# A change to a kernel

A Trainium2 kernel in raw Bass. Each change is traced through the code before it is run; then its result is given, and at the end why.

## The reference

~~~python
import numpy as np
import jax
import jax.numpy as jnp
def _softmax(x, axis=-1):
    return jax.nn.softmax(x, axis=axis)
def _gelu(x):
    return jax.nn.gelu(x, approximate=True)
def _silu(x):
    return jax.nn.silu(x)
def _sigmoid(x):
    return jax.nn.sigmoid(x)
def _layernorm(x, axis=-1, eps=1e-05):
    m = jnp.mean(x, axis=axis, keepdims=True)
    v = jnp.var(x, axis=axis, keepdims=True)
    return (x - m) / jnp.sqrt(v + eps)
def _scatter_add(tgt, idx, src, axis=0):
    return tgt.at[idx].add(src)
def _segment_sum(src, seg, n):
    return jax.ops.segment_sum(src, seg, n)
kernel_name = 'mk_rec_standalone_d1_rec_r8_c248be'
def setup_inputs(seed: int=0):
    np.random.seed(seed)
    _w = jnp.asarray
    def _rec_inputs():
        import jax
        import jax.numpy as jnp
        _rk = jax.random.key(seed)
        r_feature = -0.0002422 + 0.999987 * jax.random.normal(jax.random.fold_in(_rk, 1), (512, 200, 64), jnp.float32)
        return r_feature
    r_feature = _rec_inputs()
    def _L0_rec_setup():
        import jax, jax.numpy as jnp
        import numpy as np
        B, F, E = (256, 200, 64)
        key = jax.random.key(seed)
        k1, k2 = jax.random.split(key)
        feature = jax.random.normal(k1, (B, F, E), dtype=jnp.float32)
        weight = 0.01 * jax.random.normal(k2, (F, E, E), dtype=jnp.float32)
        return {'feature': feature, 'weight': weight}
    _L0_rec_all = _L0_rec_setup()
    _L0_rec_in = {k: v for k, v in _L0_rec_all.items() if k in ('weight',)}
    del _L0_rec_all
    return {'r_feature': r_feature, 'L0_rec_weight': _L0_rec_in['weight']}
def reference(r_feature, L0_rec_weight):
    import jax
    import jax.numpy as jnp
    def _L0_rec_ref(feature, weight):
        import jax, jax.numpy as jnp
        import numpy as np
        B, F, E = (256, 200, 64)
        bilinear = jnp.einsum('bie,ied->bid', feature, weight)
        out = jnp.einsum('bid,bjd->bij', bilinear, feature)
        return out
    y = _L0_rec_ref(r_feature, L0_rec_weight)
    return y
_drawn_inputs = setup_inputs
def setup_inputs(seed=0):
    import zlib
    import numpy as np
    out = dict(_drawn_inputs(seed))
    spreads = {}
    factors = {}
    for name, (base, spread) in spreads.items():
        noise = np.random.default_rng([zlib.crc32(name.encode()), seed]).standard_normal(out[name].shape)
        drawn = base * np.exp(spread * noise) if base else spread * noise
        out[name] = jnp.asarray(drawn.astype(out[name].dtype))
    for name, factor in factors.items():
        out[name] = (out[name] * factor).astype(out[name].dtype)
    return out
~~~

## The kernel

This version passes the check below.

~~~python
import concourse.bass as bass
from concourse import mybir
F32 = mybir.dt.float32
BATCH, FIELDS, EMB = 512, 200, 64
GROUPS = 4
HALVES = 2
QUADS = BATCH // GROUPS // 4
SLOTS_PER_HALF = 2 * QUADS
TOP, MID, TAIL = 128, 64, 8
TAIL_TILE = 32
LOW_ROWS, TOP_ROWS = range(TOP, FIELDS), range(0, TOP)
BANK = 512
BANK_PAIRS = 4
BANK_FIELDS = BANK // SLOTS_PER_HALF
MIX_UNIT = 2 * BANK_FIELDS
MIX_UNITS = {"low": -(-len(LOW_ROWS) // MIX_UNIT), "top": len(TOP_ROWS) // MIX_UNIT}
UNITS = {"mid": QUADS // 2, "tail": QUADS // 4, "top": QUADS}
SLOTS = 4
ROUNDS = {part: units // 2 // SLOTS for part, units in UNITS.items()}
DMAS = {"mid": 1, "tail": 4, "top": 1}
PARTS = ("mid", "tail", "top")
MIXES = sum(MIX_UNITS.values())
SCORES = sum(UNITS.values())
ENGINE_SCORES = SCORES // 2
SLOT_OUTS = 16 * sum(ROUNDS[p] * DMAS[p] for p in PARTS)
FREE = 1
W_PIECES = ((TOP, FIELDS), (0, TOP))
X_PIECES = 8
PIECE_QUADS = QUADS // X_PIECES
X_LOADS = 16 * X_PIECES
def scores_before(part):
    return sum(UNITS[p] for p in PARTS[:PARTS.index(part)])
def outs_before(part):
    return 16 * sum(ROUNDS[p] * DMAS[p] for p in PARTS[:PARTS.index(part)])
def mix_units(chunk):
    rows = LOW_ROWS if chunk == "low" else TOP_ROWS
    for u in range(MIX_UNITS[chunk]):
        first = rows[0] + u * MIX_UNIT
        yield u, first, min(MIX_UNIT, rows[-1] + 1 - first)
def engine_mixes(chunk, engine, before=None):
    units = MIX_UNITS[chunk] if before is None else before
    return sum(u % 2 == engine for u in range(units))
def group_mixes(engine):
    return engine_mixes("low", engine) + engine_mixes("top", engine)
def half_rows(h):
    return slice(h * EMB, (h + 1) * EMB)
def build(nc, x, weight, out_top, out_mid, out_tail):
    sb = lambda name, shape: nc.alloc_sbuf_tensor(name, shape, F32)
    w_sb = sb("w_sb", [128, FIELDS, EMB])
    x_sb = sb("x_sb", [128, 2, QUADS, FIELDS, 2])
    mixed = sb("mixed", [128, QUADS, TOP, 2])
    tile = sb("tile", [128, SLOTS, 2, HALVES, 2, FIELDS])
    psum = nc.alloc_psum_tensor("psum", [128, 2 * BANK_PAIRS, BANK], F32)
    sem = nc.alloc_semaphore
    w_loaded = [sem(f"w_loaded{n}") for n in range(len(W_PIECES))]
    x_loaded = sem("x_loaded")
    mix_ready = sem("mix_ready")
    score_ready = sem("score_ready")
    mix_copied = [sem("mix_act"), sem("mix_dve")]
    score_copied = [sem("score_act"), sem("score_dve")]
    slot_out = [sem(f"slot_out{s}") for s in range(SLOTS)]
    with nc.Block() as block:
        @block.sync
        def _(sp):
            def load_x(g, piece):
                a = piece * PIECE_QUADS
                sp.dma_start(x_sb[:, g % 2, a:a + PIECE_QUADS], x[g, :, a:a + PIECE_QUADS]).then_inc(x_loaded, 16)
            def load_w(n):
                a, b = W_PIECES[n]
                sp.dma_start(w_sb[:, a:b, :], weight[:, a:b, :]).then_inc(w_loaded[n], 16)
            def write_tile(g, part, t):
                s = t % SLOTS
                done = FREE + g * ENGINE_SCORES + scores_before(part) // 2 + t + 1
                sp.wait_ge(score_copied[0], done)
                sp.wait_ge(score_copied[1], done)
                if part == "tail":
                    for c in range(4):
                        last = TAIL_TILE * (c + 1)
                        sp.dma_start(out_tail[g, t, c], tile[last - TAIL:last, s]).then_inc(slot_out[s], 16)
                else:
                    out = out_top if part == "top" else out_mid
                    sp.dma_start(out[g, t], tile[:, s]).then_inc(slot_out[s], 16)
            for piece in range(X_PIECES):
                load_x(0, piece)
            for n in range(len(W_PIECES)):
                load_w(n)
            for g in range(GROUPS):
                written = 0
                for part in PARTS:
                    for t in range(UNITS[part] // 2):
                        write_tile(g, part, t)
                        written += 1
                        if written % 3 == 0 and written // 3 <= X_PIECES and g + 1 < GROUPS:
                            load_x(g + 1, written // 3 - 1)
            for s in range(SLOTS):
                sp.wait_ge(slot_out[s], GROUPS * SLOT_OUTS)
        @block.tensor
        def _(pe):
            def mix(g, buf, chunk):
                pe.wait_ge(w_loaded[0 if chunk == "low" else 1], 16)
                for u, first, fields in mix_units(chunk):
                    if u < BANK_PAIRS:
                        before = g * ENGINE_SCORES + (0 if chunk == "low" else scores_before("top") // 2)
                        pe.wait_ge(score_copied[u % 2], FREE + before)
                    else:
                        engine = u % 2
                        before = engine_mixes("low", engine) if chunk == "top" else 0
                        before += engine_mixes(chunk, engine, u - BANK_PAIRS + 1)
                        pe.wait_ge(mix_copied[engine], g * group_mixes(engine) + before)
                    for n in range(fields):
                        bank, r = u % BANK_PAIRS * 2 + n // BANK_FIELDS, n % BANK_FIELDS
                        for h in range(HALVES):
                            last = nc.tensor.matmul(
                                psum[half_rows(h), bank, r * SLOTS_PER_HALF:(r + 1) * SLOTS_PER_HALF],
                                w_sb[half_rows(h), first + n, :], x_sb[half_rows(h), buf, :, first + n, :],
                                start=True, stop=True)
                    last.then_inc(mix_ready, 1)
            def score(g, buf, part, matmuls):
                chunk = "top" if part == "top" else "low"
                for engine in range(2):
                    done = engine_mixes("low", engine) + (engine_mixes("top", engine) if chunk == "top" else 0)
                    pe.wait_ge(mix_copied[engine], g * group_mixes(engine) + done)
                for u in range(UNITS[part]):
                    if part == "tail" or u >= BANK_PAIRS:
                        done = (scores_before(part) + u - BANK_PAIRS) // 2 + 1
                        pe.wait_ge(score_copied[u % 2], FREE + g * ENGINE_SCORES + done)
                    for partition, piece, rows, quad, pair in matmuls(u):
                        for h in range(HALVES):
                            last = nc.tensor.matmul(
                                psum[partition:partition + len(rows), u % BANK_PAIRS * 2 + h,
                                     piece * FIELDS:(piece + 1) * FIELDS],
                                mixed[half_rows(h), quad, rows[0]:rows[-1] + 1, pair],
                                x_sb[half_rows(h), buf, quad, :, pair],
                                start=True, stop=True)
                    last.then_inc(score_ready, 1)
            def mid_matmuls(u):
                return [(pair * MID, a, range(MID), 2 * u + a, pair) for a in range(2) for pair in range(2)]
            def tail_matmuls(u):
                rows = range(MID + TAIL - TAIL_TILE, MID + TAIL)
                return [((2 * q + pair) * TAIL_TILE, a, rows, 4 * u + 2 * a + q, pair)
                        for a in range(2) for q in range(2) for pair in range(2)]
            def top_matmuls(u):
                return [(0, pair, range(TOP), u, pair) for pair in range(2)]
            for g in range(GROUPS):
                buf = g % 2
                pe.wait_ge(x_loaded, (g + 1) * X_LOADS)
                mix(g, buf, "low")
                score(g, buf, "mid", mid_matmuls)
                score(g, buf, "tail", tail_matmuls)
                mix(g, buf, "top")
                score(g, buf, "top", top_matmuls)
        def copies(eng, copy, engine):
            def copy_mix(g, chunk):
                for u, first, fields in mix_units(chunk):
                    if u % 2 != engine:
                        continue
                    ready = g * MIXES + (MIX_UNITS["low"] if chunk == "top" else 0) + u + 1
                    eng.wait_ge(mix_ready, ready)
                    bank = u % BANK_PAIRS * 2
                    i = first - (TOP if chunk == "low" else 0)
                    source = psum[:, bank:bank + 2, :].rearrange(
                        "p b (r q s) -> p q (b r) s", r=BANK_FIELDS, q=QUADS)
                    copy(mixed[:, :, i:i + fields, :], source[:, :, 0:fields, :]).then_inc(mix_copied[engine], 1)
            def copy_scores(g, part, k, slots_used=True):
                for s in range(SLOTS):
                    u = 2 * s + engine
                    ready = g * SCORES + scores_before(part) + k * (2 * SLOTS) + u + 1
                    eng.wait_ge(score_ready, ready)
                    if slots_used:
                        out = g * SLOT_OUTS + outs_before(part) + k * (16 * DMAS[part])
                        eng.wait_ge(slot_out[s], out)
                    bank = u % BANK_PAIRS * 2
                    copy(tile[:, s, engine].rearrange("p h a j -> p h (a j)"),
                         psum[:, bank:bank + 2, 0:2 * FIELDS]).then_inc(score_copied[engine], 1)
            def copy_rounds(g, part, first=0):
                with eng.Fori(first, ROUNDS[part]) as k:
                    copy_scores(g, part, k)
            def copy_rest(g):
                copy_scores(g, "tail", 0)
                copy_mix(g, "top")
                copy_rounds(g, "top")
            eng.sem_inc(score_copied[engine], FREE)
            copy_mix(0, "low")
            copy_scores(0, "mid", 0, slots_used=False)
            copy_rounds(0, "mid", first=1)
            copy_rest(0)
            with eng.Fori(1, GROUPS) as g:
                copy_mix(g, "low")
                copy_rounds(g, "mid")
                copy_rest(g)
        @block.scalar
        def _(act):
            copies(act, nc.scalar.copy, 0)
        @block.vector
        def _(dve):
            copies(dve, nc.vector.tensor_copy, 1)
def kernel(r_feature, L0_rec_weight):
    import numpy as np
    import concourse.bacc as bacc
    from concourse.bass_utils import run_bass_kernel_spmd
    x = np.asarray(r_feature).reshape(GROUPS, HALVES, QUADS, 2, FIELDS, EMB)
    x = np.ascontiguousarray(x.transpose(0, 1, 5, 2, 4, 3)).reshape(GROUPS, HALVES * EMB, QUADS, FIELDS, 2)
    w = np.asarray(L0_rec_weight).transpose(1, 0, 2)
    w = np.ascontiguousarray(np.concatenate([w, w], axis=0))
    nc = bacc.Bacc("TRN2", target_bir_lowering=False, num_devices=1)
    shapes = {
        "top": (GROUPS, QUADS // 2, TOP, 2, HALVES, 2, FIELDS),
        "mid": (GROUPS, QUADS // 4, 2 * MID, 2, HALVES, 2, FIELDS),
        "tail": (GROUPS, QUADS // 8, 4, TAIL, 2, HALVES, 2, FIELDS),
    }
    args = [nc.dram_tensor("x_dram", x.shape, F32, kind="ExternalInput").ap(),
            nc.dram_tensor("w_dram", w.shape, F32, kind="ExternalInput").ap()]
    args += [nc.dram_tensor(f"out_{n}_dram", s, F32, kind="ExternalOutput").ap() for n, s in
             ((n, shapes[n]) for n in ("top", "mid", "tail"))]
    build(nc, *args)
    r = run_bass_kernel_spmd(nc, [{"x_dram": x, "w_dram": w}], core_ids=[0]).results[0]
    top = r["out_top_dram"].transpose(0, 4, 1, 3, 5, 2, 6).reshape(GROUPS, HALVES, QUADS, 2, TOP, FIELDS)
    mid = r["out_mid_dram"].reshape(GROUPS, QUADS // 4, 2, MID, 2, HALVES, 2, FIELDS)
    mid = mid.transpose(0, 5, 1, 4, 6, 2, 3, 7).reshape(GROUPS, HALVES, QUADS, 2, MID, FIELDS)
    tail = r["out_tail_dram"].reshape(GROUPS, QUADS // 8, 2, 2, TAIL, 2, HALVES, 2, FIELDS)
    tail = tail.transpose(0, 6, 1, 5, 7, 2, 3, 4, 8).reshape(GROUPS, HALVES, QUADS, 2, TAIL, FIELDS)
    return np.concatenate([top, mid, tail], axis=4).reshape(BATCH, FIELDS, FIELDS)
~~~

## The check

Each version is built for the chip and then run in the instruction-level simulator with its race detector on. The run must end, and the outputs must be finite and agree with the reference within bounds. A version can fail by a data race, a semaphore race, a deadlock, NaN or inf, wrong values, a read of memory that it has not written, or a refusal by the build. The simulator fills memory that was never written with NaN and refuses most reads of bytes that still belong to an earlier tile.

## Change 1, to the kernel above

~~~diff
--- before.py
+++ after.py
@@ -2,192 +2,246 @@
 from concourse import mybir
 F32 = mybir.dt.float32
 BATCH, FIELDS, EMB = 512, 200, 64
-GROUPS = 4
-HALVES = 2
-QUADS = BATCH // GROUPS // 4
-SLOTS_PER_HALF = 2 * QUADS
-TOP, MID, TAIL = 128, 64, 8
-TAIL_TILE = 32
-LOW_ROWS, TOP_ROWS = range(TOP, FIELDS), range(0, TOP)
+GROUPS, SLOTS = 8, 64
+MAIN, REST = 96, 8
+TOP = MAIN + REST
+PIECES = 3
+PIECE = MAIN // PIECES
+MIX = [(16 * m, 8, 2) for m in range(5)] + [(80, 4, 2), (88, 4, 2), (MAIN, 4, 1)]
+MIXES = len(MIX)
+MADE = FIELDS // 2
 BANK = 512
 BANK_PAIRS = 4
-BANK_FIELDS = BANK // SLOTS_PER_HALF
-MIX_UNIT = 2 * BANK_FIELDS
-MIX_UNITS = {"low": -(-len(LOW_ROWS) // MIX_UNIT), "top": len(TOP_ROWS) // MIX_UNIT}
-UNITS = {"mid": QUADS // 2, "tail": QUADS // 4, "top": QUADS}
-SLOTS = 4
-ROUNDS = {part: units // 2 // SLOTS for part, units in UNITS.items()}
-DMAS = {"mid": 1, "tail": 4, "top": 1}
-PARTS = ("mid", "tail", "top")
-MIXES = sum(MIX_UNITS.values())
-SCORES = sum(UNITS.values())
-ENGINE_SCORES = SCORES // 2
-SLOT_OUTS = 16 * sum(ROUNDS[p] * DMAS[p] for p in PARTS)
-FREE = 1
-W_PIECES = ((TOP, FIELDS), (0, TOP))
-X_PIECES = 8
-PIECE_QUADS = QUADS // X_PIECES
-X_LOADS = 16 * X_PIECES
-def scores_before(part):
-    return sum(UNITS[p] for p in PARTS[:PARTS.index(part)])
-def outs_before(part):
-    return 16 * sum(ROUNDS[p] * DMAS[p] for p in PARTS[:PARTS.index(part)])
-def mix_units(chunk):
-    rows = LOW_ROWS if chunk == "low" else TOP_ROWS
-    for u in range(MIX_UNITS[chunk]):
-        first = rows[0] + u * MIX_UNIT
-        yield u, first, min(MIX_UNIT, rows[-1] + 1 - first)
-def engine_mixes(chunk, engine, before=None):
-    units = MIX_UNITS[chunk] if before is None else before
-    return sum(u % 2 == engine for u in range(units))
-def group_mixes(engine):
-    return engine_mixes("low", engine) + engine_mixes("top", engine)
+UNIT_SAMPLES = 2
+SCORES = SLOTS // UNIT_SAMPLES
+MIX_AFTER = (7, 9, 12, 14, 17, 20, 22, 24)
+UNITS = SCORES + MIXES
+STEPS = 8
+STEP_SLOTS = SLOTS // STEPS
+STEP_UNITS = STEP_SLOTS // UNIT_SAMPLES
+NEXT_STEPS_AFTER = {28: 0, 30: 1}
+STEPS_AFTER = {STEP_UNITS * n + 2: n + 2 for n in range(STEPS - 2)}
+EXPANSIONS = 3
+TILE_UNITS = 2
+TILES = SCORES // TILE_UNITS
+TILE_SLOTS = 4
 def half_rows(h):
     return slice(h * EMB, (h + 1) * EMB)
-def build(nc, x, weight, out_top, out_mid, out_tail):
+def position(m):
+    return sum(width * banks for _, width, banks in MIX[:m])
+def engine_of(u):
+    return 0 if u % 2 == 0 or u % 8 == 7 else 1
+def fields_by_position():
+    made = [[], []]
+    for first, width, banks in MIX:
+        if first == MAIN:
+            for h in range(2):
+                made[h] += range(first + h * width, first + (h + 1) * width)
+        else:
+            for bank in range(banks):
+                for h in range(2):
+                    a = h * TOP + first + bank * width
+                    made[h ^ bank] += range(a, a + width)
+    return [made[h] + made[1 - h] for h in range(2)]
+def order(g):
+    for u in range(SCORES):
+        yield "score", g, u
+        if u in MIX_AFTER and g + 1 < GROUPS:
+            yield "mix", g + 1, MIX_AFTER.index(u)
+def count_copies():
+    copies, number = [], {}
+    units = [("mix", 0, m) for m in range(MIXES)] + [unit for g in range(GROUPS) for unit in order(g)]
+    a = d = 0
+    for n, (kind, g, k) in enumerate(units):
+        engine = 0 if kind == "mix" else engine_of(k)
+        a, d = a + (engine == 0), d + (engine == 1)
+        copies.append((a, d))
+        number[kind, g, k] = n
+    return copies, number
+COPIES, NUMBER = count_copies()
+STRIDE = [COPIES[MIXES - 1 + UNITS][e] - COPIES[MIXES - 1][e] for e in range(2)]
+def build(nc, x, x_rest, weight, weight_rest, out, out_rest):
     sb = lambda name, shape: nc.alloc_sbuf_tensor(name, shape, F32)
-    w_sb = sb("w_sb", [128, FIELDS, EMB])
-    x_sb = sb("x_sb", [128, 2, QUADS, FIELDS, 2])
-    mixed = sb("mixed", [128, QUADS, TOP, 2])
-    tile = sb("tile", [128, SLOTS, 2, HALVES, 2, FIELDS])
+    w_sb = sb("w_sb", [128, TOP, EMB])
+    x_in = sb("x_in", [128, TOP, SLOTS])
+    x_now = sb("x_now", [128, SLOTS, TOP])
+    made = sb("made", [128, 2, SLOTS, MADE])
+    mixed = sb("mixed", [128, SLOTS, FIELDS])
+    tile = sb("tile", [128, TILE_SLOTS, 2, TILE_UNITS, UNIT_SAMPLES * FIELDS])
     psum = nc.alloc_psum_tensor("psum", [128, 2 * BANK_PAIRS, BANK], F32)
     sem = nc.alloc_semaphore
-    w_loaded = [sem(f"w_loaded{n}") for n in range(len(W_PIECES))]
-    x_loaded = sem("x_loaded")
-    mix_ready = sem("mix_ready")
-    score_ready = sem("score_ready")
-    mix_copied = [sem("mix_act"), sem("mix_dve")]
-    score_copied = [sem("score_act"), sem("score_dve")]
-    slot_out = [sem(f"slot_out{s}") for s in range(SLOTS)]
+    zeroed = sem("zeroed")
+    w_loaded = [sem(f"w_loaded{p}") for p in range(PIECES + 1)]
+    x_loaded = [sem(f"x_loaded{p}") for p in range(PIECES + 1)]
+    x_placed = sem("x_placed")
+    mixed_placed = sem("mixed_placed")
+    unit_ready = sem("unit_ready")
+    copied = [sem("copied_act"), sem("copied_dve")]
+    slot_out = [sem(f"slot_out{s}") for s in range(TILE_SLOTS)]
+    def piece_of(m):
+        return MIX[m][0] // PIECE
     with nc.Block() as block:
         @block.sync
         def _(sp):
-            def load_x(g, piece):
-                a = piece * PIECE_QUADS
-                sp.dma_start(x_sb[:, g % 2, a:a + PIECE_QUADS], x[g, :, a:a + PIECE_QUADS]).then_inc(x_loaded, 16)
-            def load_w(n):
-                a, b = W_PIECES[n]
-                sp.dma_start(w_sb[:, a:b, :], weight[:, a:b, :]).then_inc(w_loaded[n], 16)
-            def write_tile(g, part, t):
-                s = t % SLOTS
-                done = FREE + g * ENGINE_SCORES + scores_before(part) // 2 + t + 1
-                sp.wait_ge(score_copied[0], done)
-                sp.wait_ge(score_copied[1], done)
-                if part == "tail":
-                    for c in range(4):
-                        last = TAIL_TILE * (c + 1)
-                        sp.dma_start(out_tail[g, t, c], tile[last - TAIL:last, s]).then_inc(slot_out[s], 16)
+            def load_x(g, p):
+                if p < PIECES:
+                    fields = slice(p * PIECE, (p + 1) * PIECE)
+                    sp.dma_start(x_in[:, fields, :], x[g, :, fields, :]).then_inc(x_loaded[p], 16)
                 else:
-                    out = out_top if part == "top" else out_mid
-                    sp.dma_start(out[g, t], tile[:, s]).then_inc(slot_out[s], 16)
-            for piece in range(X_PIECES):
-                load_x(0, piece)
-            for n in range(len(W_PIECES)):
-                load_w(n)
+                    sp.dma_start(x_in[half_rows(0), MAIN:TOP, :], x_rest[g]).then_inc(x_loaded[p], 16)
+            def load_w(p):
+                if p < PIECES:
+                    fields = slice(p * PIECE, (p + 1) * PIECE)
+                    sp.dma_start(w_sb[:, fields, :], weight[:, fields, :]).then_inc(w_loaded[p], 16)
+                else:
+                    sp.dma_start(w_sb[half_rows(0), MAIN:TOP, :], weight_rest[:]).then_inc(w_loaded[p], 16)
+            for p in range(PIECES + 1):
+                load_x(0, p)
+                load_w(p)
             for g in range(GROUPS):
-                written = 0
-                for part in PARTS:
-                    for t in range(UNITS[part] // 2):
-                        write_tile(g, part, t)
-                        written += 1
-                        if written % 3 == 0 and written // 3 <= X_PIECES and g + 1 < GROUPS:
-                            load_x(g + 1, written // 3 - 1)
-            for s in range(SLOTS):
-                sp.wait_ge(slot_out[s], GROUPS * SLOT_OUTS)
+                for t in range(TILES):
+                    k = g * TILES + t
+                    s = k % TILE_SLOTS
+                    for u in range(TILE_UNITS * t, TILE_UNITS * (t + 1)):
+                        e = engine_of(u)
+                        sp.wait_ge(copied[e], COPIES[NUMBER["score", g, u]][e])
+                    sp.dma_start(out[g, t], tile[0:MAIN, s]).then_inc(slot_out[s], 16)
+                    sp.dma_start(out_rest[g, t], tile[MAIN:TOP, s, 0]).then_inc(slot_out[s], 16)
+                    if g + 1 < GROUPS and t == (3 if g == 0 else 0):
+                        sp.wait_ge(x_placed, STEPS * (g + 1))
+                        sp.wait_ge(unit_ready, NUMBER["mix", g, MIXES - 1] + 1)
+                        for p in range(PIECES + 1):
+                            load_x(g + 1, p)
+            for s in range(TILE_SLOTS):
+                sp.wait_ge(slot_out[s], 32 * (GROUPS * TILES // TILE_SLOTS))
+        @block.gpsimd
+        def _(pool):
+            nc.gpsimd.memset(x_in[half_rows(1), MAIN:TOP, :], 0.0).then_inc(zeroed, 1)
+            pool.wait_ge(zeroed, 1)
+            for g in range(GROUPS):
+                for p in range(PIECES + 1):
+                    pool.wait_ge(x_loaded[p], 16 * (g + 1))
+                for c in range(STEPS):
+                    if g > 0:
+                        pool.wait_ge(unit_ready, NUMBER["score", g - 1, (c + 1) * STEP_UNITS - 1] + 1)
+                    slots = slice(c * STEP_SLOTS, (c + 1) * STEP_SLOTS)
+                    nc.gpsimd.tensor_copy(
+                        x_now[:, slots, :], x_in[:, :, slots].rearrange("p f s -> p s f")).then_inc(x_placed, 1)
         @block.tensor
         def _(pe):
-            def mix(g, buf, chunk):
-                pe.wait_ge(w_loaded[0 if chunk == "low" else 1], 16)
-                for u, first, fields in mix_units(chunk):
-                    if u < BANK_PAIRS:
-                        before = g * ENGINE_SCORES + (0 if chunk == "low" else scores_before("top") // 2)
-                        pe.wait_ge(score_copied[u % 2], FREE + before)
+            def banks_free(n, g=None):
+                old = n - BANK_PAIRS
+                for e in range(2):
+                    if old >= 0 and (old == 0 or COPIES[old][e] > COPIES[old - 1][e]):
+                        if g is None:
+                            yield copied[e], COPIES[old][e]
+                        else:
+                            yield copied[e], g * STRIDE[e] + (COPIES[old][e] - STRIDE[e])
+            def mix(n, m):
+                first, width, banks = MIX[m]
+                bank = n % BANK_PAIRS * 2
+                for r in range(width):
+                    for swap in range(2):
+                        for h in range(1 if first == MAIN else 2):
+                            field = first + swap * width + r
+                            last = nc.tensor.matmul(
+                                psum[half_rows(h ^ swap), bank + (swap if banks == 2 else 0),
+                                     r * SLOTS:(r + 1) * SLOTS],
+                                w_sb[half_rows(h), field, :], x_in[half_rows(h), field, :],
+                                start=True, stop=True)
+                last.then_inc(unit_ready, 1)
+            def score(n, u):
+                bank = n % BANK_PAIRS * 2
+                for a in range(UNIT_SAMPLES):
+                    slot = UNIT_SAMPLES * u + a
+                    for h, rows in enumerate((TOP, MAIN)):
+                        last = nc.tensor.matmul(
+                            psum[0:rows, bank + h, a * FIELDS:(a + 1) * FIELDS],
+                            x_now[half_rows(h), slot, 0:rows], mixed[half_rows(h), slot, :], start=True, stop=True)
+                last.then_inc(unit_ready, 1)
+            def wait_step(g, u):
+                if u % STEP_UNITS == 0:
+                    steps = u // STEP_UNITS + 1
+                    pe.wait_ge(x_placed, g * STEPS + steps)
+                    pe.wait_ge(mixed_placed, g * (EXPANSIONS * STEPS) + EXPANSIONS * steps)
+            for m in range(MIXES):
+                n = NUMBER["mix", 0, m]
+                for free, value in banks_free(n):
+                    pe.wait_ge(free, value)
+                pe.wait_ge(x_loaded[piece_of(m)], 16)
+                pe.wait_ge(w_loaded[piece_of(m)], 16)
+                mix(n, m)
+            with pe.Fori(0, GROUPS - 1) as g:
+                x_there = 16 * g + 32
+                pe.compute_val(x_there)
+                for kind, to, k in order(1):
+                    n = NUMBER[kind, to, k]
+                    (free, value), = banks_free(n, g)
+                    pe.compute_val(value)
+                    if kind == "mix":
+                        pe.wait_ge(w_loaded[piece_of(k)], 16)
+                        pe.wait_ge(free, value)
+                        pe.wait_ge(x_loaded[piece_of(k)], x_there)
+                        mix(n, k)
                     else:
-                        engine = u % 2
-                        before = engine_mixes("low", engine) if chunk == "top" else 0
-                        before += engine_mixes(chunk, engine, u - BANK_PAIRS + 1)
-                        pe.wait_ge(mix_copied[engine], g * group_mixes(engine) + before)
-                    for n in range(fields):
-                        bank, r = u % BANK_PAIRS * 2 + n // BANK_FIELDS, n % BANK_FIELDS
-                        for h in range(HALVES):
-                            last = nc.tensor.matmul(
-                                psum[half_rows(h), bank, r * SLOTS_PER_HALF:(r + 1) * SLOTS_PER_HALF],
-                                w_sb[half_rows(h), first + n, :], x_sb[half_rows(h), buf, :, first + n, :],
-                                start=True, stop=True)
-                    last.then_inc(mix_ready, 1)
-            def score(g, buf, part, matmuls):
-                chunk = "top" if part == "top" else "low"
-                for engine in range(2):
-                    done = engine_mixes("low", engine) + (engine_mixes("top", engine) if chunk == "top" else 0)
-                    pe.wait_ge(mix_copied[engine], g * group_mixes(engine) + done)
-                for u in range(UNITS[part]):
-                    if part == "tail" or u >= BANK_PAIRS:
-                        done = (scores_before(part) + u - BANK_PAIRS) // 2 + 1
-                        pe.wait_ge(score_copied[u % 2], FREE + g * ENGINE_SCORES + done)
-                    for partition, piece, rows, quad, pair in matmuls(u):
-                        for h in range(HALVES):
-                            last = nc.tensor.matmul(
-                                psum[partition:partition + len(rows), u % BANK_PAIRS * 2 + h,
-                                     piece * FIELDS:(piece + 1) * FIELDS],
-                                mixed[half_rows(h), quad, rows[0]:rows[-1] + 1, pair],
-                                x_sb[half_rows(h), buf, quad, :, pair],
-                                start=True, stop=True)
-                    last.then_inc(score_ready, 1)
-            def mid_matmuls(u):
-                return [(pair * MID, a, range(MID), 2 * u + a, pair) for a in range(2) for pair in range(2)]
-            def tail_matmuls(u):
-                rows = range(MID + TAIL - TAIL_TILE, MID + TAIL)
-                return [((2 * q + pair) * TAIL_TILE, a, rows, 4 * u + 2 * a + q, pair)
-                        for a in range(2) for q in range(2) for pair in range(2)]
-            def top_matmuls(u):
-                return [(0, pair, range(TOP), u, pair) for pair in range(2)]
+                        pe.wait_ge(free, value)
+                        wait_step(g, k)
+                        score(n, k)
+            for _, g, u in order(GROUPS - 1):
+                n = NUMBER["score", g, u]
+                for free, value in banks_free(n):
+                    pe.wait_ge(free, value)
+                wait_step(g, u)
+                score(n, u)
+        def copies(eng, copy, engine):
+            def score(g, u):
+                n = NUMBER["score", g, u]
+                k = g * TILES + u // TILE_UNITS
+                eng.wait_ge(unit_ready, n + 1)
+                if k >= TILE_SLOTS:
+                    eng.wait_ge(slot_out[k % TILE_SLOTS], 32 * (k // TILE_SLOTS))
+                bank = n % BANK_PAIRS * 2
+                copy(tile[0:TOP, k % TILE_SLOTS, :, u % TILE_UNITS, :],
+                     psum[0:TOP, bank:bank + 2, 0:UNIT_SAMPLES * FIELDS]).then_inc(copied[engine], 1)
+            def mix(g, m):
+                _, width, banks = MIX[m]
+                n = NUMBER["mix", g, m]
+                bank = n % BANK_PAIRS * 2
+                if m == 0 and g >= 2:
+                    eng.wait_ge(mixed_placed, EXPANSIONS * STEPS * (g - 1))
+                eng.wait_ge(unit_ready, n + 1)
+                at = position(m)
+                copy(made[:, g % 2, :, at:at + width * banks].rearrange("p s (k r) -> p s k r", k=banks),
+                     psum[:, bank:bank + banks, 0:width * SLOTS].rearrange("p k (r s) -> p s k r", s=SLOTS)
+                     ).then_inc(copied[engine], 1)
+            def place(g, c):
+                if c == 0:
+                    eng.wait_ge(copied[0], COPIES[NUMBER["mix", g, MIXES - 1]][0])
+                if g > 0:
+                    eng.wait_ge(unit_ready, NUMBER["score", g - 1, (c + 1) * STEP_UNITS - 1] + 1)
+                slots = slice(c * STEP_SLOTS, (c + 1) * STEP_SLOTS)
+                copy(mixed[:, slots, 0:MADE], made[:, g % 2, slots, :]).then_inc(mixed_placed, 1)
+                for h in range(2):
+                    copy(mixed[half_rows(h), slots, MADE:FIELDS],
+                         made[half_rows(1 - h), g % 2, slots, :]).then_inc(mixed_placed, 1)
+            if engine == 0:
+                for m in range(MIXES):
+                    mix(0, m)
+            else:
+                for c in NEXT_STEPS_AFTER.values():
+                    place(0, c)
             for g in range(GROUPS):
-                buf = g % 2
-                pe.wait_ge(x_loaded, (g + 1) * X_LOADS)
-                mix(g, buf, "low")
-                score(g, buf, "mid", mid_matmuls)
-                score(g, buf, "tail", tail_matmuls)
-                mix(g, buf, "top")
-                score(g, buf, "top", top_matmuls)
-        def copies(eng, copy, engine):
-            def copy_mix(g, chunk):
-                for u, first, fields in mix_units(chunk):
-                    if u % 2 != engine:
+                for kind, to, k in order(g):
+                    if kind == "mix":
+                        if engine == 0:
+                            mix(to, k)
                         continue
-                    ready = g * MIXES + (MIX_UNITS["low"] if chunk == "top" else 0) + u + 1
-                    eng.wait_ge(mix_ready, ready)
-                    bank = u % BANK_PAIRS * 2
-                    i = first - (TOP if chunk == "low" else 0)
-                    source = psum[:, bank:bank + 2, :].rearrange(
-                        "p b (r q s) -> p q (b r) s", r=BANK_FIELDS, q=QUADS)
-                    copy(mixed[:, :, i:i + fields, :], source[:, :, 0:fields, :]).then_inc(mix_copied[engine], 1)
-            def copy_scores(g, part, k, slots_used=True):
-                for s in range(SLOTS):
-                    u = 2 * s + engine
-                    ready = g * SCORES + scores_before(part) + k * (2 * SLOTS) + u + 1
-                    eng.wait_ge(score_ready, ready)
-                    if slots_used:
-                        out = g * SLOT_OUTS + outs_before(part) + k * (16 * DMAS[part])
-                        eng.wait_ge(slot_out[s], out)
-                    bank = u % BANK_PAIRS * 2
-                    copy(tile[:, s, engine].rearrange("p h a j -> p h (a j)"),
-                         psum[:, bank:bank + 2, 0:2 * FIELDS]).then_inc(score_copied[engine], 1)
-            def copy_rounds(g, part, first=0):
-                with eng.Fori(first, ROUNDS[part]) as k:
-                    copy_scores(g, part, k)
-            def copy_rest(g):
-                copy_scores(g, "tail", 0)
-                copy_mix(g, "top")
-                copy_rounds(g, "top")
-            eng.sem_inc(score_copied[engine], FREE)
-            copy_mix(0, "low")
-            copy_scores(0, "mid", 0, slots_used=False)
-            copy_rounds(0, "mid", first=1)
-            copy_rest(0)
-            with eng.Fori(1, GROUPS) as g:
-                copy_mix(g, "low")
-                copy_rounds(g, "mid")
-                copy_rest(g)
+                    if engine_of(k) == engine:
+                        score(g, k)
+                    if engine == 1 and k in STEPS_AFTER:
+                        place(g, STEPS_AFTER[k])
+                    if engine == 1 and k in NEXT_STEPS_AFTER and g + 1 < GROUPS:
+                        place(g + 1, NEXT_STEPS_AFTER[k])
         @block.scalar
         def _(act):
             copies(act, nc.scalar.copy, 0)
@@ -198,25 +252,23 @@
     import numpy as np
     import concourse.bacc as bacc
     from concourse.bass_utils import run_bass_kernel_spmd
-    x = np.asarray(r_feature).reshape(GROUPS, HALVES, QUADS, 2, FIELDS, EMB)
-    x = np.ascontiguousarray(x.transpose(0, 1, 5, 2, 4, 3)).reshape(GROUPS, HALVES * EMB, QUADS, FIELDS, 2)
+    x = np.asarray(r_feature).reshape(GROUPS, SLOTS, FIELDS, EMB).transpose(0, 3, 2, 1)
+    x_main = np.ascontiguousarray(np.concatenate([x[:, :, 0:MAIN], x[:, :, TOP:FIELDS]], axis=1))
+    x_rest = np.ascontiguousarray(x[:, :, MAIN:TOP])
     w = np.asarray(L0_rec_weight).transpose(1, 0, 2)
-    w = np.ascontiguousarray(np.concatenate([w, w], axis=0))
+    w_main = np.ascontiguousarray(np.concatenate([w[:, 0:MAIN], w[:, TOP:FIELDS]], axis=0))
+    w_rest = np.ascontiguousarray(w[:, MAIN:TOP])
     nc = bacc.Bacc("TRN2", target_bir_lowering=False, num_devices=1)
-    shapes = {
-        "top": (GROUPS, QUADS // 2, TOP, 2, HALVES, 2, FIELDS),
-        "mid": (GROUPS, QUADS // 4, 2 * MID, 2, HALVES, 2, FIELDS),
-        "tail": (GROUPS, QUADS // 8, 4, TAIL, 2, HALVES, 2, FIELDS),
-    }
-    args = [nc.dram_tensor("x_dram", x.shape, F32, kind="ExternalInput").ap(),
-            nc.dram_tensor("w_dram", w.shape, F32, kind="ExternalInput").ap()]
-    args += [nc.dram_tensor(f"out_{n}_dram", s, F32, kind="ExternalOutput").ap() for n, s in
-             ((n, shapes[n]) for n in ("top", "mid", "tail"))]
+    inputs = {"x_dram": x_main, "x_rest_dram": x_rest, "w_dram": w_main, "w_rest_dram": w_rest}
+    args = [nc.dram_tensor(n, a.shape, F32, kind="ExternalInput").ap() for n, a in inputs.items()]
+    shapes = {"out_dram": (GROUPS, TILES, MAIN, 2, TILE_UNITS, UNIT_SAMPLES * FIELDS),
+              "out_rest_dram": (GROUPS, TILES, REST, TILE_UNITS, UNIT_SAMPLES * FIELDS)}
+    args += [nc.dram_tensor(n, s, F32, kind="ExternalOutput").ap() for n, s in shapes.items()]
     build(nc, *args)
-    r = run_bass_kernel_spmd(nc, [{"x_dram": x, "w_dram": w}], core_ids=[0]).results[0]
-    top = r["out_top_dram"].transpose(0, 4, 1, 3, 5, 2, 6).reshape(GROUPS, HALVES, QUADS, 2, TOP, FIELDS)
-    mid = r["out_mid_dram"].reshape(GROUPS, QUADS // 4, 2, MID, 2, HALVES, 2, FIELDS)
-    mid = mid.transpose(0, 5, 1, 4, 6, 2, 3, 7).reshape(GROUPS, HALVES, QUADS, 2, MID, FIELDS)
-    tail = r["out_tail_dram"].reshape(GROUPS, QUADS // 8, 2, 2, TAIL, 2, HALVES, 2, FIELDS)
-    tail = tail.transpose(0, 6, 1, 5, 7, 2, 3, 4, 8).reshape(GROUPS, HALVES, QUADS, 2, TAIL, FIELDS)
-    return np.concatenate([top, mid, tail], axis=4).reshape(BATCH, FIELDS, FIELDS)
+    r = run_bass_kernel_spmd(nc, [inputs], core_ids=[0]).results[0]
+    main = r["out_dram"].reshape(GROUPS, TILES, MAIN, 2, TILE_UNITS, UNIT_SAMPLES, FIELDS)
+    main = main.transpose(3, 0, 1, 4, 5, 6, 2).reshape(2, BATCH, FIELDS, MAIN)
+    rest = r["out_rest_dram"].reshape(GROUPS, TILES, REST, TILE_UNITS, UNIT_SAMPLES, FIELDS)
+    rest = rest.transpose(0, 1, 3, 4, 5, 2).reshape(BATCH, FIELDS, REST)
+    rows = [np.argsort(fields) for fields in fields_by_position()]
+    return np.concatenate([main[0][:, rows[0]], rest[:, rows[0]], main[1][:, rows[1]]], axis=2)
~~~

### Trace

1. Hunks in order.
   - Constants: 8 groups of 64 slots, a `MIX` table, an interleave `MIX_AFTER`, and `COPIES`/`NUMBER`/`STRIDE` computed in Python.
   - Buffers: `w_sb`, `x_in`, `x_now`, `made` (two halves), `mixed`, `tile` (4 slots), and the 8 PSUM banks.
   - Semaphores: `zeroed`, `w_loaded`, `x_loaded`, `x_placed`, `mixed_placed`, `unit_ready`, `copied`, `slot_out`.
   - Sync: loads by piece, and two output DMAs per tile.
   - Pool (new): a memset and 8 transposing copies per group.
   - PE: a prologue of mixes, `Fori(0, 7)`, then a last group. ACT: mixes and most scores. DVE: the other scores and `place`.
   - Host: new packing and an `argsort` unpacking.

2. Space, in bytes per partition. `w_sb`, `x_in` and `x_now` take 104·64·4 = 26624 each, together 79872. `made` is 2·64·100·4 = 51200 and `mixed` is 64·200·4 = 51200. `tile` is 4·2·2·400·4 = 25600. The total is 207872. The Trainium skill's SBUF page leaves about 208 KiB, so about 5,000 bytes remain.

3. Does `MIX` fill `made`? The positions are 0, 16, 32, 48, 64, 80, 88, 96, with a final width of 4, giving 100 = `MADE`. Width 8 takes 8·64 = 512 columns, exactly one bank.

4. Could two row tiles of PE write one bank and quadrant together? The PSUM page names that as a collision. With two banks, swap 0 sends row half h to PSUM half h of `bank`, and swap 1 sends h to half 1−h of `bank + 1`. Each bank half therefore has one row half as its writer. At m=7 only h=0 runs, so both output halves come from row half 0. Scores put h into `bank + h`. Within one unit, no two row tiles meet in one bank × quadrant; units that reuse a bank pair are kept apart by PE's waits on `copied`.

5. Field order. Half `h ^ swap` receives real field `h*TOP + first + swap*width + r`, and `made[h ^ bank] += range(a, a + width)` says the same. `mixed` half h holds its own 100 positions, then the other half's, as `made[h] + made[1 - h]` lists. `argsort` of that permutation gives the position of each field. PSUM rows are the j axis: half 0 gives 0..103 and half 1 gives 104..199. Slot 2u+a with u = 2t+tu matches the transpose `(3, 0, 1, 4, 5, 6, 2)`. The values land where the reference has them.

6. The score copy reads `psum[0:TOP, bank:bank + 2, 0:400]`, but h=1 writes only 96 rows. Who wrote partitions 96..103 of `bank + 1`? Mixes 0..3 of group 0 wrote all 512 columns of both banks of all four pairs on all 128 partitions. Those bytes are old but finite. They go to `tile[96:104, s, 1]`, while the output DMAs take `tile[0:MAIN, s]` and `tile[MAIN:TOP, s, 0]`. `start=True` clears bits and leaves data, and nothing accumulates.

7. Numbering. Group g has n = 8 + 40g + p. `engine_of` gives ACT 20 scores and DVE 12, so with 8 mixes `STRIDE` is (28, 12). The loop uses n = 48+p; 40 and 48 are multiples of 4, so banks agree on every trip.

8. `banks_free` on trip 0, where the real old units 4..7 are mixes but the table shows scores 28..31.
   - p=0: u=28 is ACT, COPIES[44] = (34, 11), so the wait is `copied[0] >= 6`. Mix 4 needs 5, so this is stronger.
   - p=1: u=29 is DVE, giving `copied[1] >= 0`, no protection. Is pair 1 free? Its last user was mix 5, ACT's sixth copy, and p=0 already waited for 6.
   - p=2: 7, which is mix 6. p=3: 8, which is mix 7.

   From p=4 on the pattern is periodic. Middle trip g=3, p=0: 3·28+6 = 90, ACT's count through u=28 of group 2 (8+2·28+26 = 90). The last group uses constants directly.

9. The prologue at n=4 has `old == 0`, which yields both engines: `copied[0] >= 1` and `copied[1] >= 0`. A wait for zero is met at once. The passing kernel never waits for zero (it adds `FREE`). The Trainium skill does not say that a wait for 0 is illegal. The printed lines also do not show `compute_val`, so its effect is left open.

10. `x_in` reuse. Sync waits `x_placed >= 8(g+1)` and `unit_ready` past mix (g, 7) before loading g+1, so Pool and PE have finished reading. PE's `16*g + 32` is the count of the load for g+1. At g=0 the load comes after tile 3, which needs scores 0..7. PE reaches mix (1, 0) only after score 7, and `k < 4` copies wait for no slot, so nobody waits in a circle. At later groups the load follows tile 0, also before mix 0.

11. `x_now` reuse. Pool's step c of g waits for score (g−1, 4c+3), the last reader of those 8 slots. PE waits `x_placed >= 8g + steps`. The memset bytes of `x_in` lie in half 1 columns 96..103 and are written before Pool's first read by the `zeroed` wait.

12. `mixed` and `made`. DVE places steps 2..7 after u = 2, 6, 10, 14, 18, 22, and steps 0, 1 of g+1 after 28, 30. Each step increments by 3.
    - u=8 wants step 2: DVE needs only score 1 before it. u=28 wants step 7: DVE needs score 21.
    - The next group's u=0 wants step 0: DVE needs score 27 and ACT's mix 7, which comes after score 24. u=4 wants step 1, after score 29.
    - Overwriting `mixed` waits for score (g−1, 4c+3). ACT's mix (g, 0) waits `24*(g-1)`, all places through g−2, which are done in group g−2.

    There is no cycle, and each rewrite follows its last reader.

13. `slot_out`. Each tile adds 32. Copies of tile k wait 32·(k//4), the full sum of both DMAs of all earlier uses, and Sync issues the next pair only after both copies. No partial count can pass. The final wait is 32·32 = 1024.

14. Operands. Pool touches only SBUF. DVE's `place` shifts 64 partitions between starts 0 and 64 with one input. Mix copies have partition plus three dims. The matmul starts are 0 and 64. Every PSUM write is fp32.

15. Weighing. No race, stale read or misplacement was found. The riskiest new access is PE's write of bank pair 1 at the first loop trip, where its own wait is for 0; the preceding `copied[0] >= 6` closes it. What remains open is the builder's treatment of zero waits and `compute_val`, and the narrow SBUF margin. The forecast is a pass.

Verdict before the run: it passes the check (chance of passing: 80 in 100).

### Result

The version passed the check. It also gave the right result on a Trainium2 chip.

## Why change 1 passed

A near version deadlocked:

~~~text
DeadlockException: Deadlock detected!
simulate(): machine quiescent with 41 timeline(s) still parked — deadlock:
  core 0 I-1085: parked on SemWait { wait: SyncWait { sync_type: semaphore, id: 105, ant_name: Some("x_loaded0"), wait_mode: sem_ge_reg, wait_value: None, wait_reg: Some("PE_tmp_1004") }, receive_overhead_ns: 29 }
  core 0 I-1731: parked on SemWait { wait: SyncWait { sync_type: semaphore, id: 111, ant_name: Some("unit_ready"), wait_mode: sem_ge_imm, wait_value: Some(17), wait_reg: None }, receive_overhead_ns: 8 }
[cut]
~~~

From that version to this one:

~~~diff
--- before.py
+++ after.py
@@ -108,5 +108,5 @@
                     sp.dma_start(out[g, t], tile[0:MAIN, s]).then_inc(slot_out[s], 16)
                     sp.dma_start(out_rest[g, t], tile[MAIN:TOP, s, 0]).then_inc(slot_out[s], 16)
-                    if g + 1 < GROUPS and t == (5 if g == 0 else 0):
+                    if g + 1 < GROUPS and t == (3 if g == 0 else 0):
                         sp.wait_ge(x_placed, STEPS * (g + 1))
                         sp.wait_ge(unit_ready, NUMBER["mix", g, MIXES - 1] + 1)
~~~

The easiest place to break is the point in group 0 where Sync loads group 1. PE runs `mix (1, 0)` straight after score 7, and that mix waits for `x_loaded0` to reach 32. Sync issues the load only after the copies of the tile named in `t == (3 if g == 0 else 0)`. Tile 3 holds scores 6 and 7, so every score Sync waits for precedes the mix in PE's order. Its other two waits are `x_placed` at 8 and `unit_ready` at 8, and neither needs group 1. Tiles 0 to 3 need no slot freed. Later groups load after tile 0, which needs scores 0 and 1.

The near version used tile 5, which needs scores 10 and 11. PE issues those only after the mix. The message shows I-1085 parked on `x_loaded0` through a PE register, and I-1731 parked on `unit_ready` for 17. `mix (1, 0)` has number 16, so 17 is its completion, and this is likely ACT waiting to copy it. Sync's own parked line is not among those printed, but the code gives it: it likely waits for a copy of a score in tile 4, scores 8 and 9, the first after the mix. The rule comes from the code: a load must not wait on work that its consumer issues later. The message confirms it.

The trace in hindsight. The forecast was right. Step 10 decided it: tile 3 needs scores 0 to 7, and `mix (1, 0)` follows score 7. It named the exact order that the near version broke, though it did not say that tile 4 would already be too late. The SBUF total of 207872 bytes, the strides (28, 12), the waits 6, 0, 7 and 8 on trip 0, the value 90 on trip 3 and the final 1024 all recount correctly. Step 15 ranked bank pair 1 as the riskiest access; step 8 does close it. The result settles the doubts in steps 9 and 15: the wait for 0, `compute_val` and the space margin were accepted. Step 9 had left `compute_val` open because its effect is not printed.

To carry over. When a single-buffered load for the next group is issued from the output loop, list the work its waits require and check that the consumer issues all of it before its first instruction that needs the loaded data.
